# A change to a kernel

A Trainium2 kernel in raw Bass. Each change is traced through the code before it is run; then its result is given, and at the end why.

## The inputs

From the reference program:

~~~python
kernel_name = 'mk_prb_d1_jaxref_r4_a749c7'
~~~

The reference program's inputs, by name, type and shape:

~~~text
L0_attn_x: float32 [8, 512, 256]
L0_attn_Wq: float32 [256, 1024]
L0_attn_Wk: float32 [256, 1024]
L0_attn_Wv: float32 [256, 1024]
L0_attn_proj: float32 [64, 64]
L0_attn_Wo: float32 [1024, 256]
L0_attn_bo: float32 [256]
L0_ffn_g1: float32 [256]
L0_ffn_g2: float32 [256]
L0_ffn_wq: float32 [256, 256]
L0_ffn_wk: float32 [256, 64]
L0_ffn_wv: float32 [256, 64]
L0_ffn_wo: float32 [256, 256]
L0_ffn_gate: float32 [256, 4]
L0_ffn_w1: float32 [4, 256, 768]
L0_ffn_w2: float32 [4, 768, 256]
L0_ffn_w3: float32 [4, 256, 768]
~~~

## The kernel

This version passes the check below. Parts that the changes do not touch are left out, as marked.

~~~python
from contextlib import ExitStack
import concourse.bass as bass
from concourse import mybir
F32 = mybir.dt.float32
F32R = mybir.dt.float32r
BF16 = mybir.dt.bfloat16
ALU = mybir.AluOpType
ACT = mybir.ActivationFunctionType
AX = mybir.AxisListType.X
P = 128
B, S, D = 8, 512, 256
NJ = S // P
KT = D // P
LN_EPS = 1e-5
RMS_EPS = 1.1920928955078125e-07
LIN_EPS = 1e-6
NH, NKV, HD = 16, 4, 16
NU = NH // 2
NQ = NH // 4
PARTS_Q = ((0, 0), (16, 1), (48, 0))
PARTS_K = ((0, 0), (16, 0), (48, 1))
SHIFT_ROW = 32
P_OFF = (0, 512, 1024, 896)
# ... lines 24 to 29 stand in the diff
    def __init__(self, sem, per):
        self.sem, self.per, self.b, self.k = sem, per, 0, 0
    def start(self, b):
        self.b, self.k = b, 0
    def link(self, eng, ins):
        self.k += 1
        assert self.k <= self.per, "more steps than counted"
        ins.then_inc(self.sem, 1)
        eng.wait_ge(self.sem, self.b * self.per + self.k)
    def end(self):
        assert self.k == self.per, (self.k, self.per)
def first(b):
    return isinstance(b, int) and b == 0
def mm3(nc, out, lh, ll, rh, rl, start, stop):
    nc.tensor.matmul(out, lh, rh, start=start, stop=False)
    nc.tensor.matmul(out, lh, rl, start=False, stop=False)
    return nc.tensor.matmul(out, ll, rh, start=False, stop=stop)
def softmax_attention(nc, x, g1, wq, wk, wv, wo, ident_d, mask_d, cos_d, sin_d, qk_d, y2_d):
# ... lines 48 to 50 left out
    with ExitStack() as ctx:
        def sb(name, shape, dt=F32):
            return ctx.enter_context(nc.sbuf_tensor(name, shape, dt))
        def sem(name):
            return ctx.enter_context(nc.semaphore(name))
        ident = sb("ident", [P, P])
# ... lines 57 to 62 left out
        WQ, WK, WV = 2 * D, 4 * 64, NKV * HD
        wA = [sb(f"wA{i}", [P, KT, WQ + WK + WV], F32R) for i in range(2)]
# ... lines 65 to 81 left out
        qs = [sb(f"qs{i}", [P, NU, S], F32R) for i in range(2)]
# ... lines 83 to 93 left out
        ps = ctx.enter_context(nc.psum_tensor("ps", [P, 8, 512], F32))
        FRONT, MAXB, EXPB, PVB, TAILB = 0, 1, 4, 6, 7
        consts_loaded = sem("consts_loaded")
        weights_loaded = sem("weights_loaded")
        pool_prep = Steps(sem("pool_prep_step"), 1)
        dve_prep = Steps(sem("dve_prep_step"), 3)
        weights_ready = sem("weights_ready")
        zeros_ready = sem("zeros_ready")
# ... lines 102 to 106 left out
        ln_steps = Steps(sem("ln_step"), 6)
# ... lines 108 to 111 left out
        parts_steps = Steps(sem("parts_step"), 6)
# ... lines 113 to 183 left out
        def load_stacks(sp, f, e, par, half):
# ... lines 185 to 188 left out
            elif first(f):
                sp.wait_ge(zeros_ready, 1)
            if half == 0:
                sp.wait_ge(parts_stored, 16 * 3 * (f + 1))
            sp.dma_start(q[SHIFT_ROW:SHIFT_ROW + 65:64, us, :],
                         zrow[:].broadcast_to([2, NU // 2, S])).then_inc(stacked[half], 16)
# ... lines 195 to 201 left out
        def pe_part(pe, f, m, e, t, par):
            for what, n, k in order(f, m, e, t):
                if what == "front":
                    bank = ps[:, FRONT, :]
# ... lines 206 to 251 left out
                elif what == "exp":
# ... lines 253 to 257 left out
                    at = 0
# ... lines 259 to 266 left out
                elif what == "pv":
# ... lines 268 to 272 left out
                    for i in range(NJ):
                        w = S - i * P
                        for s in range(4):
                            last = nc.tensor.matmul(ps[32 * s:32 * s + 32, PVB, i * P:], v32[1 - par][:, i, n, :],
                                                    prob[:, n % 2, s, P_OFF[i]:P_OFF[i] + w],
                                                    start=(i == 0), stop=(i == NJ - 1),
                                                    tile_position=(0, 32 * s))
# ... lines 280 to 305 left out
        def act_part(act, f, m, e, t, par):
            for what, n, k in order(f, m, e, t):
                if what == "front" and n < KT:
                    act.wait_ge(front_psum, NF * f + n + 1)
                    nc.scalar.copy(xrT[0][:, n, :], ps[:, FRONT, :]).then_inc(front_hi, 1)
# ... lines 311 to 324 left out
                elif what == "pv":
# ... lines 326 to 328 left out
                    nc.scalar.copy(oT[:, n % 2, :], ps[:, PVB, :]).then_inc(pv_evac, 1)
                elif what == "tail" and n < KT:
                    act.wait_ge(tail_psum, NT * t + n + 1)
                    nc.scalar.copy(o2T[0][:, n, :], ps[:, TAILB, :]).then_inc(tail_hi, 1)
        def dve_part(dve, f, m, e, t, par):
# ... lines 334 to 338 left out
            for what, n, k in order(f, m, e, t):
                bank = ps[:, FRONT, :]
                if what == "stats":
# ... lines 342 to 354 left out
                    nc.vector.tensor_scalar(vin[:, 1, :], vt[:], RMS_EPS, None, ALU.add).then_inc(stats_ready, 1)
                elif what == "rows":
# ... lines 357 to 359 left out
                    for j in range(NJ):
                        nc.vector.tensor_scalar(xr[:, j, :], x_sb[:, j, :], mv[:, j, 0:1], sc[:, j:j + 1],
                                                ALU.subtract, ALU.mult).then_inc(xr_ready, 1)
                elif what == "front":
                    if n < KT:
                        dve.wait_ge(front_hi, KT * f + n + 1)
                        nc.vector.tensor_tensor(xrT[1][:, n, :], bank, xrT[0][:, n, :].bitcast(F32),
                                                ALU.subtract).then_inc(front_evac, 1)
                    elif n < 8:
# ... lines 369 to 372 left out
                        nc.vector.tensor_tensor((rs if rot else rc)[:, T, :], bank, (sin if rot else cos)[:],
                                                ALU.mult).then_inc(front_evac, 1)
# ... lines 375 to 394 left out
                elif what == "ot":
                    dve.wait_ge(ot_psum, NQ * e + n + 1)
                    o = ps[:, TAILB, :].rearrange("p (j s c) -> p j s c", j=NJ, s=4)
                    nc.vector.reciprocal(rsum[:], o[:, :, :, HD]).then_inc(ot_recip, 1)
                    dve.wait_ge(ot_recip, NQ * e + n + 1)
                    nc.vector.tensor_tensor(on2[:, :, n * 64:(n + 1) * 64].rearrange("p j (s c) -> p j s c", s=4),
                                            o[:, :, :, 0:HD], rsum[:].unsqueeze(3).broadcast_to([P, NJ, 4, HD]),
                                            ALU.mult).then_inc(ot_evac, 1)
                elif what == "tail":
                    if n < KT:
                        dve.wait_ge(tail_hi, KT * t + n + 1)
                        nc.vector.tensor_tensor(o2T[1][:, n, :], ps[:, TAILB, :], o2T[0][:, n, :].bitcast(F32),
                                                ALU.subtract).then_inc(tail_evac, 1)
# ... lines 408 to 414 left out
        def pool_part(pool, f, m, e, t, par):
            if f is None:
                return
            if not first(f):
# ... lines 419 to 424 left out
            for T in range(3):
                pool.wait_ge(front_evac, NF * f + 2 * T + 4)
                if T == 0 and not first(f):
                    pool.wait_ge(parts_stored, 16 * 3 * f)
                parts_steps.link(pool, nc.gpsimd.tensor_tensor(qk[:, 0, T, :], rc[:, T, :], rs[:, T, :], ALU.add))
                parts_steps.link(pool, nc.gpsimd.tensor_tensor(rc[:, T, :], rc[:, T, :], rs[:, T, :], ALU.add))
                nc.gpsimd.tensor_tensor(qk[:, 1, T, :], rc[:, T, :], qk[:, 0, T, :].bitcast(F32),
                                        ALU.subtract).then_inc(parts_ready, 1)
            parts_steps.end()
# ... lines 434 to 447 left out
        def _(sp):
            sp.dma_start(ident[:], ident_d).then_inc(consts_loaded, 16)
            sp.dma_start(mask, mask_d).then_inc(consts_loaded, 16)
            sp.dma_start(cos[:], cos_d).then_inc(consts_loaded, 16)
            sp.dma_start(sin[:], sin_d).then_inc(consts_loaded, 16)
            sp.dma_start(g1c[:], g1.rearrange("(k p) -> p k", p=P), allow_slow_non_contiguous=True).then_inc(consts_loaded, 16)
            sp.dma_start(raw[:, :, 0:D], wq.rearrange("(k p) n -> p k n", p=P)).then_inc(weights_loaded, 16)
            sp.dma_start(raw[:, :, D:D + WV], wk.rearrange("(k p) n -> p k n", p=P)).then_inc(weights_loaded, 16)
            sp.dma_start(raw[:, :, D + WV:D + 2 * WV], wv.rearrange("(k p) n -> p k n", p=P)).then_inc(weights_loaded, 16)
# ... lines 457 to 460 left out
        def _(pe):
            pe.wait_ge(consts_loaded, 16 * 5)
            nc.tensor.transpose(ps[:, TAILB, 0:P], mask, ident[:]).then_inc(mask_turned, 1)
            pe.wait_ge(weights_ready, 2)
            pe.wait_ge(zeros_ready, 1)
# ... lines 466 to 470 left out
        def _(pool):
            nc.gpsimd.memset(mhalf[:], -0.5)
            for i in range(2):
                nc.gpsimd.memset(v32[i][:], 0.0)
                nc.gpsimd.memset(qs[i][:].bitcast(F32), 0.0)
                nc.gpsimd.memset(kp[i][:].bitcast(F32), 0.0)
            nc.gpsimd.memset(negm[:], 0.0)
            pool_prep.link(pool, nc.gpsimd.memset(zrow[:], 0.0))
            for i in range(2):
                last = nc.gpsimd.memset(v32[i][:, :, :, HD:HD + 1], 1.0)
            last.then_inc(zeros_ready, 1)
            program(pool, pool_part)
        @block.vector
        def _(dve):
            dve.wait_ge(consts_loaded, 16 * 5)
            nc.vector.tensor_copy(identb[:], ident[:])
# ... lines 487 to 490 left out
            for kt in range(KT):
                ins = nc.vector.tensor_scalar(raw[:, kt, 0:D + 2 * WV], raw[:, kt, 0:D + 2 * WV],
                                              g1c[:, kt:kt + 1], None, ALU.mult)
            dve_prep.link(dve, ins)
# ... lines 495 to 498 left out
            for kt in range(KT):
                qv = raw[:, kt, 0:D].rearrange("p (h c) -> p h c", c=HD)
                kv = raw[:, kt, D:D + WV].rearrange("p (h c) -> p h c", c=HD)
                nc.vector.tensor_copy(hi[:, kt, 0:D], raw[:, kt, 0:D])
                nc.vector.tensor_copy(hi[:, kt, WQ + WK:], raw[:, kt, D + WV:D + 2 * WV])
                for src, at, n in ((qv, D, D), (kv, WQ + P, WV), (kv, WQ + P + WV, WV)):
                    dst = hi[:, kt, at:at + n].rearrange("p (h c) -> p h c", c=HD)
                    nc.vector.tensor_scalar(dst[:, :, 0:8], src[:, :, 8:16], -1.0, None, ALU.mult)
                    nc.vector.tensor_copy(dst[:, :, 8:16], src[:, :, 0:8])
                for at in (WQ, WQ + WV):
                    nc.vector.tensor_copy(hi[:, kt, at:at + WV], raw[:, kt, D:D + WV])
            dve_prep.link(dve, nc.vector.tensor_copy(wO[0][:], on2[:, 0:KT, :]))
            for kt in range(KT):
                h32 = hi[:, kt, :].bitcast(F32)
                qv = raw[:, kt, 0:D].rearrange("p (h c) -> p h c", c=HD)
                kv = raw[:, kt, D:D + WV].rearrange("p (h c) -> p h c", c=HD)
                for src, at, n in ((raw[:, kt, 0:D], 0, D), (raw[:, kt, D:D + WV], WQ, WV),
                                   (raw[:, kt, D:D + WV], WQ + WV, WV), (raw[:, kt, D + WV:D + 2 * WV], WQ + WK, WV)):
                    nc.vector.tensor_tensor(lo[:, kt, at:at + n], src, h32[:, at:at + n], ALU.subtract)
                for src, at, n in ((qv, D, D), (kv, WQ + P, WV), (kv, WQ + P + WV, WV)):
                    dst = lo[:, kt, at:at + n].rearrange("p (h c) -> p h c", c=HD)
                    h = h32[:, at:at + n].rearrange("p (h c) -> p h c", c=HD)
                    nc.vector.scalar_tensor_tensor(out=dst[:, :, 0:8], in0=src[:, :, 8:16], scalar=-1.0, in1=h[:, :, 0:8],
                                                   op0=ALU.mult, op1=ALU.subtract)
                    nc.vector.tensor_tensor(dst[:, :, 8:16], src[:, :, 0:8], h[:, :, 8:16], ALU.subtract)
            dve_prep.link(dve, nc.vector.tensor_tensor(wO[1][:], on2[:, 0:KT, :], wO[0][:].bitcast(F32), ALU.subtract))
            dve.wait_ge(zeros_ready, 1)
# ... lines 526 to 531 left out
def linear_attention(nc, x, wq, wk, wv, proj, wo, bo, ident_d, sel_d, y2_d, z_d, r1_d):
# ... lines 533 to 535 left out
    with ExitStack() as ctx:
        def sb(name, shape, dt=F32):
            return ctx.enter_context(nc.sbuf_tensor(name, shape, dt))
        def sem(name):
            return ctx.enter_context(nc.semaphore(name))
        ident = sb("ident2", [P, P])
# ... lines 542 to 544 left out
        WQ, WK, WV = ([sb(f"{n}{i}", [P, KT, INNER], F32R) for i in range(2)] for n in ("WQ", "WK", "WV"))
# ... lines 546 to 550 left out
        vin = sb("vin2", [P, NJ])
        inv = sb("inv2", [P, NJ])
        xb = sb("xb", [P, NJ, D])
# ... lines 554 to 576 stand in the diff
        turned = sem("w_turned")
        turned_copied = sem("w_turned_copied")
        folded = sem("w_folded")
        hi_made = sem("w_hi_made")
        lo_made = sem("w_lo_made")
# ... lines 582 to 587 stand in the diff
        stats_ready = sem("stats2_ready")
        roots_ready = sem("roots2_ready")
        ln_steps = Steps(sem("ln2_step"), 2)
# ... lines 591 to 593 left out
        xb_ready = sem("xb_ready")
        ring_psum = sem("ring_psum")
        t_hi = sem("t_hi")
# ... lines 597 to 610 stand in the diff
        qs_hi = sem("qs_hi")
        qs_lo = sem("qs_lo")
        kw_psum = sem("kw_psum")
        kw_hi = sem("kw_hi")
        kw_lo = sem("kw_lo")
        y_psum = sem("y_psum")
        y_evac = sem("y_evac")
# ... lines 618 to 625 stand in the diff
            if u < 0:
                eng.wait_ge(ring_evac_dve, NRD * base + KT + u + 1)
            elif u < 16 and u % 4 >= 2:
                eng.wait_ge(ring_evac_act, NRA * base + 2 * (u // 4) + u % 4 - 1)
            elif u < 16:
# ... lines 631 to 633 left out
        def pe_turn(pe, n):
            for kt in range(KT):
                if not first(n):
# ... lines 637 to 639 left out
                for j in range(NJ):
                    last = nc.tensor.transpose(ps[:, RING + kt, j * P:(j + 1) * P], xn[:, j, kt * P:(kt + 1) * P], ident[:])
                last.then_inc(ring_psum, 1)
        def pe_out(pe, e, j):
            if j == 0:
                pe.wait_ge(qs_lo, NP_ * (e + 1))
                pe.wait_ge(kw_lo, NKW * (e + 1))
            elif j == 2:
                pe.wait_ge(y_evac, 2 * e + 1)
            for p in range(NP_):
                l = [QS[i][:, p, j * P:(j + 1) * P] for i in range(2)]
# ... lines 651 to 661 stand in the diff
            if p < 2:
                pe.wait_ge(kw_lo, NKW * (e + 1) - 1 + p)
            else:
                pe.wait_ge(qs_ready, NP_ * e + p - 1)
            nc.tensor.matmul(ps[:, DB + p % 2, :], SEL[:, p, :], rdT[:], start=True, stop=True).then_inc(spread_psum, 1)
        def pe_part(pe, b, n):
            pe.wait_ge(ring_evac_dve, NRD * b + KT)
            for u in range(16):
                j, w, half = u // 4, (WK, WK, WV, WV)[u % 4], u % 2
                ring_free(pe, b, u)
                for kt in range(KT):
                    l = [xnT[i][:, kt, j * P:(j + 1) * P] for i in range(2)]
                    r = [w[i][:, kt, half * 512:(half + 1) * 512] for i in range(2)]
                    last = mm3(nc, ps[:, RING + u % 2, :], *l, *r, kt == 0, kt == KT - 1)
# ... lines 676 to 686 stand in the diff
                ring_free(pe, b, 16 + p)
                for kt in range(KT):
                    l = [WQ[i][:, kt, p * P:(p + 1) * P] for i in range(2)]
                    last = mm3(nc, ps[:, RING + p % 2, :], *l, xnT[0][:, kt, :], xnT[1][:, kt, :], kt == 0, kt == KT - 1)
                last.then_inc(ring_psum, 1)
            def kw(i):
                if i == 0:
                    pe.wait_ge(kv_lo, 2 * (b + 1))
                if i >= 2:
                    pe.wait_ge(kw_lo, NKW * b + i - 1)
                elif not first(b):
                    pe.wait_ge(qs_ready, NP_ * b - 1 + i)
                for a in range(2):
                    p = 2 * i + a
                    last = mm3(nc, ps[:, DB + i % 2, a * D:(a + 1) * D], KV[0][:, p, :], KV[1][:, p, :],
                               WO[0][:, p, :], WO[1][:, p, :], True, True)
                last.then_inc(kw_psum, 1)
# ... lines 704 to 737 stand in the diff
                pe_out(pe, e, j)
        def act_turn(act, n):
# ... lines 740 to 755 stand in the diff
                    if not first(b):
# ... lines 757 to 780 stand in the diff
            for j in range(NJ):
                last = nc.vector.bn_stats(st[:, j, :], xn[:, j, :])
            ln_steps.link(dve, last)
# ... lines 784 to 786 left out
            ln_steps.link(dve, last)
            nc.vector.tensor_scalar(vin[:], mv[:, :, 1:2].rearrange("p j o -> p (j o)"), LN_EPS, None,
                                    ALU.add).then_inc(stats_ready, 1)
            ln_steps.end()
        def dve_xn(dve, n):
            dve.wait_ge(roots_ready, n + 1)
            for j in range(NJ):
                nc.vector.tensor_scalar(xn[:, j, :], xn[:, j, :], mv[:, j, 0:1], inv[:, j:j + 1],
                                        ALU.subtract, ALU.mult).then_inc(xn_ready, 1)
        def dve_r1(dve, n):
            dve.wait_ge(xn_ready, NJ * (n + 1))
            dve.wait_ge(y2_loaded, 16 * (n + 1))
            nc.vector.tensor_tensor(r1[:], r1[:], xn[:], ALU.add).then_inc(r1_ready, 1)
        def dve_turn(dve, n):
            for kt in range(KT):
                dve.wait_ge(t_hi, KT * n + kt + 1)
                nc.vector.tensor_tensor(xnT[1][:, kt, :], ps[:, RING + kt, :], xnT[0][:, kt, :].bitcast(F32),
                                        ALU.subtract).then_inc(ring_evac_dve, 1)
        def dve_z(dve, e, i):
            dve.wait_ge(y_psum, NJ * e + 2 * i + 2)
            dve.wait_ge(xb_ready, e + 1)
            nc.vector.tensor_tensor(xb[:, 2 * i:2 * i + 2, :], ps[:, YB, :].rearrange("p (j d) -> p j d", j=2),
                                    xb[:, 2 * i:2 * i + 2, :], ALU.add).then_inc(y_evac, 1)
        def dve_scale(dve, e, p):
            dve.wait_ge(spread_psum, NP_ * e + p + 1)
# ... lines 812 to 818 stand in the diff
            for j in range(NJ):
                for h in range(2):
                    dve.wait_ge(ring_psum, NR * b + KT + 4 * j + h + 1)
                    nc.vector.tensor_scalar(kf[:, j, h * 512:(h + 1) * 512], ps[:, RING + h, :], 0.0, LIN_EPS,
                                            ALU.max, ALU.add).then_inc(ring_evac_dve, 1)
# ... lines 824 to 834 stand in the diff
                    dve.wait_ge(den_psum, b)
                dve.wait_ge(ring_psum, NR * b + KT + 16 + p + 1)
                nc.vector.tensor_scalar(qf[:, p, :], ps[:, RING + p % 2, :], 0.0, LIN_EPS,
                                        ALU.max, ALU.add).then_inc(ring_evac_dve, 1)
            def kw(i):
                dve.wait_ge(kw_hi, NKW * b + i + 1)
                nc.vector.tensor_tensor(KW[1][:, 2 * i:2 * i + 2, :], ps[:, DB + i % 2, :].rearrange("p (a d) -> p a d", a=2),
# ... lines 842 to 871 stand in the diff
                dve_z(dve, e, i)
        def pool_norm(pool, n):
            pool.wait_ge(stats_ready, n + 1)
            nc.gpsimd.tensor_tensor(inv[:], vin[:], mhalf[:], ALU.pow).then_inc(roots_ready, 1)
        def pool_bias(pool, b):
            pool.wait_ge(xb_loaded, 16 * (b + 1))
            nc.gpsimd.tensor_tensor(xb[:], xb[:], bob[:].unsqueeze(1).broadcast_to([P, NJ, D]),
                                    ALU.add).then_inc(xb_ready, 1)
        def pool_load(pool, n):
            if not first(n):
# ... lines 882 to 884 left out
        def pool_part(pool, b, n):
            if n is not None:
                pool_load(pool, n)
            if not first(b):
# ... lines 889 to 892 left out
        def pool_low(pool, e):
            for p in range(NP_):
                pool.wait_ge(qs_hi, NP_ * e + p + 1)
                nc.gpsimd.tensor_tensor(QS[1][:, p, :], qs[:, p % NQR, :], QS[0][:, p, :].bitcast(F32),
                                        ALU.subtract).then_inc(qs_lo, 1)
        def sync_load(sp, n):
            if not first(n):
                sp.wait_ge(r1_stored, 16 * n)
            sp.dma_start(r1[:], y2_v[n]).then_inc(y2_loaded, 16)
        def sync_part(sp, b, n):
# ... lines 903 to 906 left out
            if not first(b):
# ... lines 908 to 917 left out
            part(eng, B - 1, None)
        block = ctx.enter_context(nc.Block())
        @block.sync
# ... lines 921 to 933 stand in the diff
            sync_load(sp, 0)
            program(sp, sync_part)
# ... lines 936 to 939 left out
        def _(pe):
            pe.wait_ge(consts_loaded, 16 * 5)
            for i in range(2):
                pe.wait_ge(w_loaded, 16 * 4)
                for p in range(NP_):
                    for kt in range(KT):
                        c = p * D + kt * P
                        last = nc.tensor.transpose(ps[:, c // 512, c % 512:c % 512 + P],
                                                   kf[:, 2 * i + kt, p * P:(p + 1) * P], ident[:])
# ... lines 949 to 952 left out
                for kt in range(KT):
                    for p in range(NP_):
                        c = p * P
                        last = nc.tensor.matmul(ps[:, 4 + 2 * kt + c // 512, c % 512:c % 512 + P],
                                                qf[:, p // 2, (p % 2) * D + kt * P:(p % 2) * D + (kt + 1) * P], pblk[:],
# ... lines 958 to 964 stand in the diff
            pe_finish(pe, B - 1)
# ... lines 966 to 972 stand in the diff
                act.wait_ge(turned, i + 1)
                if i:
                    act.wait_ge(folded, 1)
                nc.scalar.copy(qf[:, 0:4, :], ps[:, 0:4, :]).then_inc(turned_copied, 1)
                act.wait_ge(folded, i + 1)
                for kt in range(KT):
                    nc.scalar.copy(w[0][:, kt, :].rearrange("p (b n) -> p b n", b=2),
# ... lines 980 to 986 stand in the diff
        @block.gpsimd
        def _(pool):
            nc.gpsimd.memset(pblk[:], 0.0).then_inc(pblk_zero, 1)
            nc.gpsimd.memset(mhalf[:], -0.5).then_inc(mhalf_ready, 1)
            pool.wait_ge(mhalf_ready, 1)
# ... lines 992 to 999 stand in the diff
            program(pool, pool_part)
# ... lines 1001 to 1018 stand in the diff
                    last = nc.vector.tensor_tensor(w[1][:, kt, :].rearrange("p (b n) -> p b n", b=2),
                                                   ps[:, 4 + 2 * kt:6 + 2 * kt, :],
                                                   w[0][:, kt, :].rearrange("p (b n) -> p b n", b=2).bitcast(F32),
                                                   ALU.subtract)
# ... lines 1023 to 1029 left out
def experts(nc, g2, gate, w1, w2, w3, ident_d, z_d, r1_d, out):
# ... lines 1031 to 1033 left out
    with ExitStack() as ctx:
        def sb(name, shape, dt=F32):
            return ctx.enter_context(nc.sbuf_tensor(name, shape, dt))
        def sem(name):
            return ctx.enter_context(nc.semaphore(name))
        ident = sb("ident3", [P, P])
# ... lines 1040 to 1068 left out
        ps = ctx.enter_context(nc.psum_tensor("ps3", [P, 8, 512], F32))
        YB = 4
        consts_loaded = sem("consts3_loaded")
        w_loaded = [sem(f"w3_loaded{i}") for i in range(3)]
        hi_steps = Steps(sem("w3_hi"), 3 * NE)
        w_split = sem("w3_split")
        gate_steps0 = Steps(sem("gate_prep"), 2)
        zeros_ready = sem("zeros3_ready")
        r1_loaded = sem("r1_loaded")
        z_loaded = sem("z_loaded")
        n_steps = Steps(sem("norm3_step"), 3)
# ... lines 1080 to 1087 left out
        gate_steps = Steps(sem("gate_step"), 10)
# ... lines 1089 to 1100 left out
        def pe_turn(pe, n):
            if not first(n):
                pe.wait_ge(h_ready, NH_ * n)
            pe.wait_ge(xf_ready, NJ * (n + 1))
            for kt in range(KT):
                for j in range(NJ):
                    last = nc.tensor.transpose(ps[:, kt, j * P:(j + 1) * P], xf[:, j, kt * P:(kt + 1) * P], ident[:])
# ... lines 1108 to 1116 left out
        def pe_part(pe, b, n):
            def hidden(i):
# ... lines 1119 to 1121 left out
                elif i == 1:
# ... lines 1123 to 1125 left out
                for w, bank in ((W1, 2 * (i % 2)), (W3, 2 * (i % 2) + 1)):
                    for kt in range(KT):
                        l = [w[h][:, e, kt, m * P:(m + 1) * P] for h in range(2)]
                        last = mm3(nc, ps[:, bank, :], *l, xfT[0][:, kt, :], xfT[1][:, kt, :], kt == 0, kt == KT - 1)
                last.then_inc(ab_psum, 1)
            def down(i):
                e, m = divmod(i, NM)
                pe.wait_ge(h_lo, NH_ * b + i + 1)
                if m == 0 and not (first(b) and e == 0):
                    pe.wait_ge(y_evac, NE * b + e)
                for j in range(NJ):
                    l = [hT[h][:, i % NHR, j * P:(j + 1) * P] for h in range(2)]
                    last = mm3(nc, ps[:, YB + j, 0:D], *l, W2[0][:, e, m, :], W2[1][:, e, m, :], m == 0, m == NM - 1)
# ... lines 1139 to 1149 left out
        def act_turn(act, n):
            for kt in range(KT):
                act.wait_ge(xt_psum, KT * n + kt + 1)
                nc.scalar.copy(xfT[0][:, kt, :], ps[:, kt, :]).then_inc(xt_hi, 1)
# ... lines 1154 to 1156 left out
        def act_part(act, b, n):
            for i in range(NH_ + 1):
# ... lines 1159 to 1165 left out
                if i:
# ... lines 1167 to 1172 left out
                    nc.scalar.copy(hT[0][:, k % NHR, :], h32[:, k % 2, :]).then_inc(h_hi, 1)
# ... lines 1174 to 1176 left out
        def dve_norm(dve, n):
# ... lines 1178 to 1188 left out
            nc.vector.scalar_tensor_tensor(out=ms[:], in0=ms[:], scalar=RMS_EPS, in1=var,
                                           op0=ALU.add, op1=ALU.add).then_inc(ms_ready, 1)
# ... lines 1191 to 1194 left out
            for j in range(NJ):
                nc.vector.tensor_scalar(xf[:, j, :], r1[:, j, :], inv[:, j:j + 1], None, ALU.mult).then_inc(xf_ready, 1)
        def dve_turn(dve, n):
            for kt in range(KT):
                dve.wait_ge(xt_hi, KT * n + kt + 1)
                nc.vector.tensor_tensor(xfT[1][:, kt, :], ps[:, kt, :], xfT[0][:, kt, :].bitcast(F32),
                                        ALU.subtract).then_inc(xt_lo, 1)
        def dve_gate(dve, n):
# ... lines 1203 to 1209 left out
            nc.vector.tensor_tensor(lg[:], lg[:], wide(lmax[:]), ALU.subtract).then_inc(lmax_ready, 1)
# ... lines 1211 to 1228 left out
            nc.vector.tensor_tensor(comb[:], comb[:], wide(lsum[:]), ALU.mult).then_inc(comb_ready, 1)
            s.end()
        comb_ready = sem("comb_ready")
        def dve_part(dve, b, n):
            def weigh(e):
# ... lines 1234 to 1239 left out
                for j in range(NJ):
                    last = nc.vector.scalar_tensor_tensor(out=acc[:, j, :], in0=ps[:, YB + j, 0:D], scalar=comb[:, j, e:e + 1],
                                                          in1=acc[:, j, :], op0=ALU.mult, op1=ALU.add)
                last.then_inc(y_evac, 1)
            for i in range(NH_):
# ... lines 1245 to 1247 left out
                elif not first(b):
                    dve.wait_ge(h_lo, NH_ * b - 1 + i)
                nc.vector.tensor_tensor(h32[:, i % 2, :], sl[:, i % 2, :], ps[:, 2 * (i % 2) + 1, :],
                                        ALU.mult).then_inc(h_ready, 1)
# ... lines 1252 to 1263 left out
        def pool_part(pool, b, n):
            if n is not None:
                pool_load(pool, n)
            for i in range(NH_):
                pool.wait_ge(h_hi, NH_ * b + i + 1)
                nc.gpsimd.tensor_tensor(hT[1][:, i % NHR, :], h32[:, i % 2, :], hT[0][:, i % NHR, :].bitcast(F32),
                                        ALU.subtract).then_inc(h_lo, 1)
# ... lines 1271 to 1274 left out
        def pool_acc(pool, n):
            pool.wait_ge(z_loaded, 16 * (n + 1))
            pool.wait_ge(r1_loaded, 16 * (n + 1))
            nc.gpsimd.tensor_tensor(acc, acc, r1, ALU.add).then_inc(acc_ready, 1)
        def pool_load(pool, n):
            if not first(n):
# ... lines 1281 to 1299 left out
        def _(sp):
            sp.dma_start(ident[:], ident_d).then_inc(consts_loaded, 16)
            sp.dma_start(g2c[:], g2.rearrange("(k p) -> p k", p=P), allow_slow_non_contiguous=True).then_inc(consts_loaded, 16)
            sp.dma_start(graw[:], gate.rearrange("(k p) e -> p k e", p=P)).then_inc(consts_loaded, 16)
# ... lines 1304 to 1313 left out
        def _(pe):
            pe.wait_ge(consts_loaded, 16 * 3)
# ... lines 1316 to 1325 left out
        def _(pool):
            nc.gpsimd.memset(mhalf[:], -0.5).then_inc(zeros_ready, 1)
            pool.wait_ge(zeros_ready, 1)
# ... lines 1329 to 1334 left out
        def _(dve):
            nc.vector.memset(over[:], 0.0)
            dve.wait_ge(consts_loaded, 16 * 3)
            for kt in range(KT):
                last = nc.vector.tensor_scalar(G[0][:, kt, :], graw[:, kt, :], g2c[:, kt:kt + 1], None, ALU.mult)
            gate_steps0.link(dve, last)
            for kt in range(KT):
                last = nc.vector.scalar_tensor_tensor(out=G[1][:, kt, :], in0=graw[:, kt, :], scalar=g2c[:, kt:kt + 1],
                                                      in1=G[0][:, kt, :].bitcast(F32), op0=ALU.mult, op1=ALU.subtract)
            gate_steps0.link(dve, last)
            for i, (e, k) in enumerate(CH):
                dve.wait_ge(w_loaded[i % 3], 16 * (i // 3 + 1))
                if k < 2:
                    w = (W1, W3)[k]
                    src = chunk(i).rearrange("p (k n) -> p k n", n=HID)
                    for kt in range(KT):
                        last = nc.vector.tensor_scalar(w[0][:, e, kt, :], src[:, kt, :], g2c[:, kt:kt + 1], None, ALU.mult)
                    hi_steps.link(dve, last)
                    for kt in range(KT):
                        last = nc.vector.scalar_tensor_tensor(out=w[1][:, e, kt, :], in0=src[:, kt, :],
                                                              scalar=g2c[:, kt:kt + 1], in1=w[0][:, e, kt, :].bitcast(F32),
                                                              op0=ALU.mult, op1=ALU.subtract)
                else:
                    src = chunk(i).rearrange("p (k n) -> p k n", n=D)
                    hi_steps.link(dve, nc.vector.tensor_copy(W2[0][:, e, :, :], src))
                    last = nc.vector.tensor_tensor(W2[1][:, e, :, :], src, W2[0][:, e, :, :].bitcast(F32), ALU.subtract)
# ... lines 1361 to 1368 left out
def build(nc, t, out):
# ... lines 1370 to 1373 left out
    softmax_attention(nc, t['L0_attn_x'], t['L0_ffn_g1'], t['L0_ffn_wq'], t['L0_ffn_wk'], t['L0_ffn_wv'],
                      t['L0_ffn_wo'], t['ident'], t['mask'], t['cos'], t['sin'], qk_d, y2_d)
    linear_attention(nc, t['L0_attn_x'], t['L0_attn_Wq'], t['L0_attn_Wk'], t['L0_attn_Wv'], t['L0_attn_proj'],
                     t['L0_attn_Wo'], t['L0_attn_bo'], t['ident'], t['sel'], y2_d, z_d, r1_d)
    experts(nc, t['L0_ffn_g2'], t['L0_ffn_gate'], t['L0_ffn_w1'], t['L0_ffn_w2'], t['L0_ffn_w3'], t['ident'],
            z_d, r1_d, out)
# ... lines 1380 to 1394 stand in the diff
    }
def kernel(**inputs):
    import numpy as np
# ... lines 1398 to 1400 left out
    arrays = {f"in_{n}": np.ascontiguousarray(inputs[n]) for n in _INS}
    arrays |= {f"in_{n}": a for n, a in constants().items()}
    t = {n[3:]: nc.dram_tensor(n, a.shape, mybir.dt.from_np(a.dtype), kind="ExternalInput").ap()
# ... lines 1404 to 1408 left out
~~~

## The check

Each version is built for the chip and then run in the instruction-level simulator with its race detector on. The run must end, and the outputs must be finite and agree with the reference within bounds. A version can fail by a data race, a semaphore race, a deadlock, NaN or inf, wrong values, a read of memory that it has not written, or a refusal by the build. The simulator fills memory that was never written with NaN and refuses most reads of bytes that still belong to an earlier tile. The race detector takes semaphore waits and drains, with what follows from them, as order. Queue order serves between TensorE's matmuls and transposes, except in the row-tile case below; on another engine it does not order a compute instruction's write after an earlier compute instruction's read, whatever the distance. It also counts as data races, when nothing orders them, two engines on one PSUM bank and 32-partition quadrant, reads included; two matmuls from different row tiles of one tiling mode into one bank and quadrant; and two Pool instructions in which different Q7 cores both read or both write the same 16 partitions, the cores being counted from each operand's start partition. A wait on an engine's compute instruction covers its earlier compute instructions. Most reads of SBUF or PSUM bytes last written under another tensor's name are refused, padding included.

## Change 1, to the kernel above

~~~diff
--- before.py
+++ after.py
@@ -24,6 +24,8 @@
 LH, LD = 16, 64
 INNER = LH * LD
 NP_ = LH // 2
+PW = 2 * LD + 1
+CT = 32
 NE, HID = 4, 768
 NM = HID // P
 class Steps:
@@ -554,23 +556,24 @@
         r1 = sb("r1", [P, NJ, D])
         xnT = [sb(f"xnT{i}", [P, KT, S], F32R) for i in range(2)]
         kf = sb("kf", [P, NJ, INNER])
-        va = sb("va", [P, NJ, INNER])
-        ones = sb("ones", [P, 1])
-        hm = sb("hm", [P, 2])
+        va = sb("va", [P, NJ, NP_, PW])
+        epsb = sb("epsb", [P, 1])
+        hm = sb("hm", [P, NP_, CT])
         SEL = sb("SEL", [P, NP_, P], F32R)
+        lowm = sb("lowm", [P, 1])
         KV = [sb(f"KV{i}", [P, NP_, P], F32R) for i in range(2)]
         KW = [sb(f"KW{i}", [P, NP_, D], F32R) for i in range(2)]
-        kss = sb("kss", [P, NP_, 2])
+        kss = sb("kss", [P, NP_, CT])
         qf = sb("qf", [P, NP_, S])
-        rd = sb("rd", [P, NJ, LH])
-        rh = sb("rh", [P, NJ, LH], F32R)
-        rdz = sb("rdz", [P, NJ, P])
         rdT = sb("rdT", [P, S], F32R)
         NQR = 4
         qs = sb("qs", [P, NQR, S])
+        kvf = qs[:, 0:2, :].rearrange("p a (q c) -> p (a q) c", c=P)
+        rd, rh = qs[:, 3, :], qs[:, 2, :].bitcast(F32R)
         QS = [sb(f"QS{i}", [P, NP_, S], F32R) for i in range(2)]
         ps = ctx.enter_context(nc.psum_tensor("ps2", [P, 8, 512], F32))
-        RING, KVB, DB, SUMB, YB = 0, 2, 4, 6, 7
+        RING, KVB, DENB, DB, YB = 0, 2, 4, 5, 7
+        NUM = [(KVB + i // 3, (i % 3) * PW) for i in range(NP_)]
         consts_loaded = sem("consts2_loaded")
         w_loaded = sem("w2_loaded")
         pblk_zero = sem("pblk_zero")
@@ -582,6 +585,7 @@
         pool_lo_made = sem("w_pool_lo_made")
         zeros_ready = sem("zeros2_ready")
         mhalf_ready = sem("mhalf2_ready")
+        ones_ready = sem("ones2_ready")
         x_loaded = sem("x2_loaded")
         y2_loaded = sem("y2_loaded")
         xb_loaded = sem("xb_loaded")
@@ -597,14 +601,15 @@
         ring_evac_dve = sem("ring_evac_dve")
         ring_evac_act = sem("ring_evac_act")
         kv_psum = sem("kv_psum")
+        kv_evac = sem("kv_evac")
+        kvt_psum = sem("kvt_psum")
         kv_hi = sem("kv_hi")
         kv_lo = sem("kv_lo")
-        sums_psum = sem("sums_psum")
         kss_ready = sem("kss_ready")
         den_psum = sem("den_psum")
-        div_steps = Steps(sem("div_step"), 3)
+        den_evac = sem("den_evac")
         rd_ready = sem("rd_ready")
-        rdt_psum = sem("rdt_psum")
+        rd_hi = sem("rd_hi")
         rdt_ready = sem("rdt_ready")
         spread_psum = sem("spread_psum")
         qs_ready = sem("qs_ready")
@@ -618,8 +623,8 @@
         z_stored = sem("z_stored")
         NR = 16 + NP_ + KT
         NRD, NRA = 8 + NP_ + KT, 8
-        DEN = 64
-        OUT_AFTER = (7, 10, 13, 15)
+        SPREAD_AFTER = range(4, 4 + NP_)
+        OUT_AFTER = range(12, 12 + NJ)
         NKW = NP_ // 2
         def ring_free(eng, base, u):
             u -= 2
@@ -651,11 +656,6 @@
                 last = mm3(nc, ps[:, YB, (j % 2) * D:(j % 2 + 1) * D], *l, KW[0][:, p, :], KW[1][:, p, :],
                            p == 0, p == NP_ - 1)
             last.then_inc(y_psum, 1)
-        def pe_turn_den(pe, e):
-            pe.wait_ge(rd_ready, e + 1)
-            for j in range(NJ):
-                last = nc.tensor.transpose(ps[:, KVB, j * P:(j + 1) * P], rdz[:, j, :], ident[:])
-            last.then_inc(rdt_psum, 1)
         def pe_spread(pe, e, p):
             if p == 0:
                 pe.wait_ge(rdt_ready, e + 1)
@@ -676,11 +676,8 @@
                 last.then_inc(ring_psum, 1)
                 if first(b):
                     continue
-                if u == 0:
-                    pe_turn_den(pe, b - 1)
-                elif u <= NP_ // 2:
-                    pe_spread(pe, b - 1, 2 * u - 2)
-                    pe_spread(pe, b - 1, 2 * u - 1)
+                if u in SPREAD_AFTER:
+                    pe_spread(pe, b - 1, SPREAD_AFTER.index(u))
                 elif u in OUT_AFTER:
                     pe_out(pe, b - 1, OUT_AFTER.index(u))
             def query(p):
@@ -704,34 +701,35 @@
             query(0)
             query(1)
             pe.wait_ge(ring_evac_dve, NRD * b + KT + 8)
-            for p in range(NP_):
-                for j in range(NJ):
-                    last = nc.tensor.matmul(ps[:, SUMB, p:p + 1], kf[:, j, p * P:(p + 1) * P], ones[:],
-                                            start=(j == 0), stop=(j == NJ - 1))
-            last.then_inc(sums_psum, 1)
             pe.wait_ge(ring_evac_act, NRA * (b + 1))
             for p in range(NP_):
+                bank, at = NUM[p]
                 for j in range(NJ):
-                    last = nc.tensor.matmul(ps[:, KVB + p // 4, (p % 4) * P:(p % 4 + 1) * P], va[:, j, p * P:(p + 1) * P],
-                                            kf[:, j, p * P:(p + 1) * P], start=(j == 0), stop=(j == NJ - 1))
+                    last = nc.tensor.matmul(ps[:, bank, at:at + PW], kf[:, j, p * P:(p + 1) * P], va[:, j, p, :],
+                                            start=(j == 0), stop=(j == NJ - 1))
             last.then_inc(kv_psum, 1)
-            for p in range(2, NP_):
+            query(2)
+            query(3)
+            pe.wait_ge(kv_evac, b + 1)
+            pe.wait_ge(kss_ready, b + 1)
+            for p in range(NP_):
+                last = nc.tensor.transpose(ps[:, KVB + p // 4, (p % 4) * P:(p % 4 + 1) * P], kvf[:, p, :], ident[:])
+            last.then_inc(kvt_psum, 1)
+            for p in range(4, NP_):
                 query(p)
             if n is not None:
                 pe_turn(pe, n)
             kw(0)
-            kw(1)
-            pe.wait_ge(kss_ready, b + 1)
             pe.wait_ge(ring_evac_dve, NRD * b + KT + 8 + NP_)
-            for j in range(NJ):
-                for p in range(NP_):
-                    last = nc.tensor.matmul(ps[:, SUMB, DEN + j * LH + 2 * p:DEN + j * LH + 2 * p + 2],
-                                            qf[:, p, j * P:(j + 1) * P], kss[:, p, :], start=True, stop=True)
+            for g in range(2):
+                for c in range(4):
+                    p = 4 * g + c
+                    last = nc.tensor.matmul(ps[CT * c:CT * c + CT, DENB, :], kss[:, p, :], qf[:, p, :],
+                                            start=(g == 0), stop=(g == 1), tile_position=(0, CT * c))
             last.then_inc(den_psum, 1)
-            kw(2)
-            kw(3)
+            for i in range(1, NKW):
+                kw(i)
         def pe_finish(pe, e):
-            pe_turn_den(pe, e)
             for p in range(NP_):
                 pe_spread(pe, e, p)
             for j in range(NJ):
@@ -740,16 +738,13 @@
             for kt in range(KT):
                 act.wait_ge(ring_psum, NR * n + kt + 1)
                 nc.scalar.copy(xnT[0][:, kt, :], ps[:, RING + kt, :]).then_inc(t_hi, 1)
-        def act_turn_den(act, e):
-            act.wait_ge(rdt_psum, e + 1)
-            nc.scalar.copy(rdT[:], ps[:, KVB, :]).then_inc(rdt_ready, 1)
         def act_high(act, e, p):
             act.wait_ge(qs_ready, NP_ * e + p + 1)
             nc.scalar.copy(QS[0][:, p, :], qs[:, p % NQR, :]).then_inc(qs_hi, 1)
-        HIGH_BEFORE = ((0, 1), (2,), (3, 4, 5, 6), (7,), (), (), (), ())
+        HIGH_BEFORE = ((), (), (0, 1), (2,), (3, 4, 5), (6,), (7,), ())
         def act_part(act, b, n):
             if not first(b):
-                act_turn_den(act, b - 1)
+                act_rd(act, b - 1)
                 act.wait_ge(kv_psum, b)
             for j in range(NJ):
                 for h in range(2):
@@ -757,24 +752,37 @@
                         for p in HIGH_BEFORE[2 * j + h]:
                             act_high(act, b - 1, p)
                     act.wait_ge(ring_psum, NR * b + KT + 4 * j + 2 + h + 1)
-                    nc.scalar.copy(va[:, j, h * 512:(h + 1) * 512], ps[:, RING + h, :]).then_inc(ring_evac_act, 1)
+                    nc.scalar.copy(va[:, j, 4 * h:4 * h + 4, 0:P],
+                                   ps[:, RING + h, :].rearrange("p (q c) -> p q c", c=P)).then_inc(ring_evac_act, 1)
             act.wait_ge(kv_psum, b + 1)
+            for bank in range(3):
+                m = min(3, NP_ - 3 * bank)
+                last = nc.scalar.copy(kvf[:, 3 * bank:3 * bank + m, :],
+                                      ps[:, KVB + bank, 0:m * PW].rearrange("p (q c) -> p q c", c=PW)[:, :, 0:P])
+            last.then_inc(kv_evac, 1)
+            act.wait_ge(kvt_psum, b + 1)
             for a in range(2):
-                nc.scalar.copy(diagonal(KV[0], a), ps_diagonal(a)).then_inc(kv_hi, 1)
+                nc.scalar.copy(diagonal(KV[0], a), diagonal(kvt, a)).then_inc(kv_hi, 1)
             if n is not None:
                 act_turn(act, n)
             for i in range(NKW):
+                if i == 1:
+                    act.wait_ge(den_psum, b + 1)
+                    nc.scalar.activation(rd, ps[:, DENB, :], ACT.Identity, bias=epsb[:]).then_inc(den_evac, 1)
                 act.wait_ge(kw_psum, NKW * b + i + 1)
                 nc.scalar.copy(KW[0][:, 2 * i:2 * i + 2, :], ps[:, DB + i % 2, :].rearrange("p (a d) -> p a d", a=2)
                                ).then_inc(kw_hi, 1)
         def act_finish(act, e):
-            act_turn_den(act, e)
+            act_rd(act, e)
             for p in range(NP_):
                 act_high(act, e, p)
+        def act_rd(act, e):
+            act.wait_ge(rd_ready, e + 1)
+            nc.scalar.copy(rh, rd).then_inc(rd_hi, 1)
+        va_k = va[:, 0:2, :, :].rearrange("p j q c -> p (j q c)")[:, 0:KT * INNER].rearrange("p (k n) -> p k n", k=KT)
+        kvt = ps[:, KVB:KVB + 2, :].rearrange("p b (q c) -> p (b q) c", c=P)
         def diagonal(t, a):
             return t[64 * a:64 * a + 64, :, LD * a:LD * a + LD]
-        def ps_diagonal(a):
-            return ps[64 * a:64 * a + 64, KVB:KVB + 2, :].rearrange("p b (q c) -> p (b q) c", c=P)[:, :, LD * a:LD * a + LD]
         def dve_stats(dve, n):
             ln_steps.start(n)
             dve.wait_ge(x_loaded, 16 * (n + 1))
@@ -812,7 +820,7 @@
             if p >= NQR:
                 dve.wait_ge(qs_lo, NP_ * e + p - NQR + 1)
             nc.vector.tensor_tensor(qs[:, p % NQR, :], ps[:, DB + p % 2, :], qf[:, p, :], ALU.mult).then_inc(qs_ready, 1)
-        SCALE_AFTER = ((), (0, 1, 2, 3, 4, 5), (6, 7), (), (), (), (), ())
+        SCALE_AFTER = ((), (), (0,), (1, 2, 3), (4,), (5, 6, 7), (), ())
         def dve_part(dve, b, n):
             if not first(b):
                 dve.wait_ge(kv_psum, b)
@@ -824,11 +832,12 @@
                     if not first(b):
                         for p in SCALE_AFTER[2 * j + h]:
                             dve_scale(dve, b - 1, p)
+                    if h and j == 0 and not first(b):
+                        dve_rd(dve, b - 1)
                 if n is not None and j:
                     (dve_stats, dve_xn, dve_r1)[j - 1](dve, n)
                 if j >= 2 and not first(b):
                     dve_z(dve, b - 1, j - 2)
-            div_steps.start(b)
             def query(p):
                 if p == 0 and not first(b):
                     dve.wait_ge(qs_ready, NP_ * b)
@@ -842,30 +851,33 @@
                                         KW[0][:, 2 * i:2 * i + 2, :].bitcast(F32), ALU.subtract).then_inc(kw_lo, 1)
             query(0)
             query(1)
-            dve.wait_ge(sums_psum, b + 1)
-            nc.vector.tensor_tensor(kss[:], hm[:].unsqueeze(1).broadcast_to([P, NP_, 2]),
-                                    ps[:, SUMB, 0:NP_].unsqueeze(2).broadcast_to([P, NP_, 2]), ALU.mult).then_inc(kss_ready, 1)
+            dve.wait_ge(kv_evac, b + 1)
+            for bank in range(3):
+                m = min(3, NP_ - 3 * bank)
+                sums = ps[:, KVB + bank, 0:m * PW].rearrange("p (q c) -> p q c", c=PW)[:, :, P:P + 1]
+                last = nc.vector.tensor_tensor(kss[:, 3 * bank:3 * bank + m, :], hm[:, 3 * bank:3 * bank + m, :],
+                                               sums.broadcast_to([P, m, CT]), ALU.mult)
+            last.then_inc(kss_ready, 1)
+            query(2)
+            query(3)
             for a in range(2):
                 dve.wait_ge(kv_hi, 2 * b + a + 1)
-                nc.vector.tensor_tensor(diagonal(KV[1], a), ps_diagonal(a), diagonal(KV[0], a).bitcast(F32),
+                nc.vector.tensor_tensor(diagonal(KV[1], a), diagonal(kvt, a), diagonal(KV[0], a).bitcast(F32),
                                         ALU.subtract).then_inc(kv_lo, 1)
-            for p in range(2, NP_):
+            for p in range(4, NP_):
                 query(p)
             if n is not None:
                 dve_turn(dve, n)
-            kw(0)
-            kw(1)
-            dve.wait_ge(den_psum, b + 1)
-            div_steps.link(dve, nc.vector.tensor_scalar(rd[:], ps[:, SUMB, DEN:DEN + NJ * LH].rearrange("p (j h) -> p j h", j=NJ),
-                                                        LIN_EPS, None, ALU.add))
-            div_steps.link(dve, nc.vector.reciprocal(rd[:], rd[:]))
-            div_steps.link(dve, nc.vector.tensor_copy(rh[:], rd[:]))
-            nc.vector.tensor_copy(rdz[:, :, 0:LH], rh[:].bitcast(F32))
-            nc.vector.tensor_tensor(rdz[:, :, 64:64 + LH], rd[:], rh[:].bitcast(F32), ALU.subtract).then_inc(rd_ready, 1)
-            div_steps.end()
-            kw(2)
-            kw(3)
+            for i in range(NKW):
+                kw(i)
+        def dve_rd(dve, e):
+            dve.wait_ge(den_evac, e + 1)
+            nc.vector.reciprocal(rd, rd).then_inc(rd_ready, 1)
+            dve.wait_ge(rd_hi, e + 1)
+            nc.vector.scalar_tensor_tensor(out=rdT[:], in0=rh.bitcast(F32), scalar=lowm[:, 0:1], in1=rd,
+                                           op0=ALU.mult, op1=ALU.add).then_inc(rdt_ready, 1)
         def dve_finish(dve, e):
+            dve_rd(dve, e)
             for p in range(NP_):
                 dve_scale(dve, e, p)
             for i in range(2):
@@ -921,13 +933,13 @@
         def _(sp):
             sp.dma_start(ident[:], ident_d).then_inc(consts_loaded, 16)
             sp.dma_start(bob[:], bo.rearrange("(a d) -> a d", a=1).broadcast_to([P, D])).then_inc(consts_loaded, 16)
-            sp.dma_start(qf[:, 4:6, :].rearrange("p a n -> p (a n)"), sel_d).then_inc(consts_loaded, 16)
+            sp.dma_start(qf[:, 4:7, :].rearrange("p a n -> p (a n)")[:, 0:NP_ * P + 1], sel_d).then_inc(consts_loaded, 16)
             sp.wait_ge(pblk_zero, 1)
             for a in range(2):
                 sp.dma_start(pblk[64 * a:64 * a + 64, 64 * a:64 * a + 64], proj).then_inc(consts_loaded, 16)
             for i, w in enumerate((wq, wk)):
                 sp.dma_start(kf[:, 2 * i:2 * i + 2, :], w.rearrange("(k p) n -> p k n", p=P)).then_inc(w_loaded, 16)
-            sp.dma_start(va[:, 0:KT, :],
+            sp.dma_start(va_k,
                          wv.rearrange("(k p) n -> p k n", p=P)).then_inc(w_loaded, 16)
             sp.dma_start(qs[:].rearrange("p a n -> p (a n)").rearrange("p (k n) -> p k n", k=NP_),
                          wo.rearrange("(k p) n -> p k n", p=P)).then_inc(w_loaded, 16)
@@ -958,7 +970,8 @@
                                                 start=True, stop=True)
                 last.then_inc(folded, 1)
             pe.wait_ge(lo_made, 2)
-            pe.wait_ge(zeros_ready, 2)
+            pe.wait_ge(zeros_ready, 3)
+            pe.wait_ge(ones_ready, 1)
             pe.wait_ge(pool_lo_made, 2)
             pe_turn(pe, 0)
             program(pe, pe_part)
@@ -966,7 +979,7 @@
         @block.scalar
         def _(act):
             act.wait_ge(w_loaded, 16 * 4)
-            nc.scalar.copy(WV[0][:], va[:, 0:KT, :]).then_inc(hi_made, 1)
+            nc.scalar.copy(WV[0][:], va_k).then_inc(hi_made, 1)
             nc.scalar.copy(WO[0][:], qs[:].rearrange("p a n -> p (a n)").rearrange("p (k n) -> p k n", k=NP_)
                            ).then_inc(hi_made, 1)
             for i, w in enumerate((WQ, WK)):
@@ -980,7 +993,7 @@
                                    ps[:, 4 + 2 * kt:6 + 2 * kt, :]).then_inc(hi_made, 1)
             act.wait_ge(lo_made, 2)
             act.wait_ge(pool_lo_made, 2)
-            act.wait_ge(zeros_ready, 2)
+            act.wait_ge(zeros_ready, 3)
             act_turn(act, 0)
             program(act, act_part)
             act_finish(act, B - 1)
@@ -992,8 +1005,10 @@
             pool.wait_ge(hi_made, 2)
             nc.gpsimd.tensor_tensor(WO[1][:], qs[:].rearrange("p a n -> p (a n)").rearrange("p (k n) -> p k n", k=NP_),
                                     WO[0][:].bitcast(F32), ALU.subtract).then_inc(pool_lo_made, 1)
-            nc.gpsimd.tensor_tensor(WV[1][:], va[:, 0:KT, :], WV[0][:].bitcast(F32),
+            nc.gpsimd.tensor_tensor(WV[1][:], va_k, WV[0][:].bitcast(F32),
                                     ALU.subtract).then_inc(pool_lo_made, 1)
+            pool.wait_ge(pool_lo_made, 2)
+            nc.gpsimd.memset(va[:, :, :, P:PW].rearrange("p j q c -> p (j q) c"), 1.0).then_inc(ones_ready, 1)
             pool_load(pool, 0)
             pool_norm(pool, 0)
             pool.wait_ge(consts_loaded, 16 * 5)
@@ -1001,18 +1016,23 @@
             pool_low(pool, B - 1)
         @block.vector
         def _(dve):
-            nc.vector.memset(ones[:], 1.0)
-            nc.vector.memset(hm[:], 0.0)
-            nc.vector.memset(rdz[:], 0.0).then_inc(zeros_ready, 1)
+            nc.vector.memset(epsb[:], LIN_EPS)
+            nc.vector.memset(hm[:], 0.0).then_inc(zeros_ready, 1)
             dve.wait_ge(zeros_ready, 1)
-            for a in range(2):
-                nc.vector.memset(hm[64 * a:64 * a + 64, a:a + 1], 1.0)
             for i in range(2):
-                nc.vector.tensor_copy(KV[i][:], rdz[:, 0:1, :].broadcast_to([P, NP_, P]))
+                for c in range(0, P, CT):
+                    last = nc.vector.tensor_copy(KV[i][:, :, c:c + CT], hm[:])
+            last.then_inc(zeros_ready, 1)
+            dve.wait_ge(zeros_ready, 2)
+            for g in range(2):
+                for a in range(2):
+                    r = 2 * g + a
+                    nc.vector.memset(hm[64 * a:64 * a + 64, 4 * g:4 * g + 4, r:r + CT // 2 + 1:CT // 2], 1.0)
             dve.wait_ge(consts_loaded, 16 * 5)
+            nc.vector.tensor_copy(lowm[:], qf[:, 6, 0:1])
             nc.vector.tensor_copy(SEL[:].rearrange("p q c -> p (q c)"), qf[:, 4:6, :].rearrange("p a n -> p (a n)")
                                   ).then_inc(zeros_ready, 1)
-            dve.wait_ge(zeros_ready, 2)
+            dve.wait_ge(zeros_ready, 3)
             for i, w in enumerate((WQ, WK)):
                 for kt in range(KT):
                     dve.wait_ge(hi_made, 2 + 2 * i + kt + 1)
@@ -1380,15 +1400,18 @@
 def constants():
     import numpy as np
     q, k = np.arange(P)[:, None], np.arange(P)[None, :]
-    sel = np.zeros((P, NP_, P), dtype=np.float32)
-    for h in range(LH):
-        sel[[h, LD + h], h // 2, h % 2 * LD:h % 2 * LD + LD] = 1.0
+    sel = np.zeros((P, NP_ * P + 1), dtype=np.float32)
+    for p in range(NP_):
+        for a in range(2):
+            r, c = CT * (p % 4) + 2 * (p // 4) + a, p * P + a * LD
+            sel[[r, r + CT // 2], c:c + LD] = 1.0
+    sel[np.arange(P) % CT >= CT // 2, NP_ * P] = -1.0
     inv_freq = (np.float32(1.0) / np.float32(10000.0) ** (np.arange(0, HD, 2, dtype=np.float32) / np.float32(HD)))
     angle = (np.arange(S, dtype=np.float32)[:, None] * inv_freq.astype(np.float32)[None, :]).astype(np.float32)
     angle = np.tile(np.concatenate([angle, angle], axis=-1).T, (P // HD, 1))
     return {
         'ident': np.eye(P, dtype=np.float32),
-        'sel': sel.reshape(P, NP_ * P),
+        'sel': sel,
         'mask': np.where(k > q, np.float32(-1e30), np.float32(0.0)).astype(np.float32),
         'cos': np.ascontiguousarray(np.cos(angle), dtype=np.float32),
         'sin': np.ascontiguousarray(np.sin(angle), dtype=np.float32),
~~~

### Trace

1. Hunks in order.
- Constants PW=129, CT=32.
- Buffers: va becomes [P,4,8,129]. ones, rdz, rd and rh are dropped. epsb and lowm are added. hm and kss become [P,8,32]. kvf (qs slots 0 and 1), rh (slot 2) and rd (slot 3) alias qs. Banks: RING 0-1, KVB 2-3, DENB 4, DB 5-6, YB 7. NUM puts 3,3,2 groups in banks 2,3,4.
- Semaphores: ones_ready, kv_evac, kvt_psum, den_evac and rd_hi are new. sums_psum, div_step and rdt_psum are gone.
- Schedule: spreads after u=4..11, outputs after u=12..15.
- PE: token sums ride in column 128. KV is transposed after evacuation. The denominator uses column tiles.
- ACT: new va layout, kvf copy, den evacuation, act_rd. SCALE_AFTER and HIGH_BEFORE move.
- DVE: kss per bank, dve_rd.
- Setup: sel has 1025 columns, va_k staging, zeros_ready counts to 3, Pool writes the ones.
- constants(): new row layout and the -1 column.

2. Staging. `qf[:, 4:7, :]...[:, 0:NP_ * P + 1]` takes 1025 of 1536 elements, and column 1024 is qf[:,6,0], which lowm copies. The printed fold accesses touch qf rows 0..3 only. Query(6) overwrites that row later on DVE. Is that write after read ordered? The SEL copy increments zeros_ready after the lowm copy, and DVE waits for 3, so it is. va_k needs 2048 of 2*8*129=2064 elements, which fits.

3. Ones column. Pool waits `pool_lo_made, 2` (its own reads) and earlier `hi_made, 2` (ACT's reads of va_k), then writes column 128. PE waits `ones_ready, 1`. ACT later writes only columns 0:P, after ring_psum from a PE that has already waited for ones_ready. All bytes read by the 129-column operand therefore have a writer.

4. DVE setup. hm is zeroed (1), waited for, copied into KV[0] and KV[1] in four 32-column blocks (2), waited for, then set to one. For g=1, a=1, r=3 the slice 3:20:16 gives 3 and 19. The wait for 3 covers hm, lowm and epsb. ACT's wait for 3 covers epsb before the bias read. PE waits for 3. No printed wait still assumes a total of 2.

5. KV groups. Offsets are 0,129,258 and the last end is 387, inside 512. Each p closes before the next p starts in its bank, so a first_mm clear of the bits spoils no open sum and leaves data intact, as the Trainium skill's PSUM page states. The output is [k feature, v], with sums in column 128. The transpose gives [v, k], the old orientation, so kw is unchanged in meaning.

6. Banks 2-4 in one block. ACT copies out after kv_psum and increments kv_evac. DVE waits for kv_evac before reading the sums, so the two readers do not meet in a bank. PE waits for kv_evac and kss_ready before transposing into 2-3 and before den in 4. ACT reads the transposes after kvt_psum. DVE follows half by half on kv_hi: ACT may be on partitions 64-127 while DVE is on 0-63, which are different quadrants. Next block's write to 2-3 follows kw(0)'s `kv_lo` wait. Next write to 4: does PE know ACT's den read is finished? pe_spread waits rdt_ready, which follows dve_rd's `den_evac` wait. It is ordered for every b>0.

7. Denominator. For c=0..3 and g=0,1, outputs go to partitions 32c..32c+31 of bank 4, M=32, 512 columns. The tile position's column 32c matches the output start. The four open groups are in different quadrants, so starts clear only their own. All four are one row tile, so column tiles may share the bank. g=0 fills rows 0,1,16,17 and g=1 rows 2,3,18,19; the others add zero. Unused rows become 0+1e-6, whose reciprocal is finite and meets SEL zeros.

8. Split. Rows below 16 in each 32 have lowm 0: rdT is rd rounded to F32R. Rows from 16 have -1: rd-rh. sel rows 32*(p%4)+2*(p//4)+a and +16 match kss columns 2g+a and +16. The two inputs start at partition 0, so the quadrant rule for two SBUF inputs is kept.

9. The qs alias. ACT writes kvf after `kv_psum, b+1`. PE reached that after pe_out(b-1), which waited `qs_lo` 8b, and Pool's reads followed ACT's qs_hi. All of block b-1's slot reads are finished. The rd write waits den_psum, later still. At b=0 slot users are the WO staging reads, and PE's `pool_lo_made, 2` covers them. Can dve_scale(0) overwrite kvf before the transposes finish? DVE waited kv_hi, which follows kvt_psum. Can scale(2) and scale(3) overwrite rh and rd under the rdT instruction? Same-engine order does not serve, but scale waits spread_psum, PE's spread waits rdt_ready, and rd_hi covers ACT's read. In-place reciprocal to the second read: rd_hi follows rd_ready, so the write is complete.

10. kss, rdT and qf reuse. kss is rewritten after kv_evac b+1, which lies after PE's den of b-1. rdT is rewritten after den_evac, hence after every spread of the earlier block. query(0) waits qs_ready 8b, and the shown `den_psum, b` wait remains.

11. Bank 5/6 handover. kw(0), kw(1) wait qs_ready 8b-1 and 8b, then kw_lo. Spread 0,1 wait kw_lo 4(e+1)-1 and 4(e+1), each on its matching bank. Moving kw(1) behind den does not alter this.

12. Run of a middle block for a cycle. DVE drains u=0,1, then dve_rd; ACT's act_rd needs only rd_ready. Spread 0 follows u=4; DVE scales 0. After u=5 DVE scales 1,2,3, needing PE's u=6 (frees on u=4's DVE evacuation) and u=7 (u=5's). ACT takes high 0,1 before evacuating u=6, high 2 before u=7. Scale 4 after u=8 needs low 0, available. Scales 5,6,7 after u=9 need spreads after u=9,10,11 and lows 1,2,3. High 3 comes before ACT's u=10 evacuation and needs only scale 3. u=10 and u=11 wait on DVE evacuations already made.

13. Last trips. After u=12 PE waits for low 7. High 6 precedes u=11's evacuation and high 7 follows it, needing qs_ready 8 only. It is met. dve_z(0) at the end of j=2 needs outputs after u=12 and u=13, whose ring slots ACT frees. The output after u=14 needs y_evac 2e+1, already given. dve_xn at j=2 needs Pool's root. Pool's order in block is left out, but stats come at the end of j=1, before any scale needs a low, so either order proceeds.

14. Block tail. PE: query 0,1, KV, query 2,3, transposes, query 4..7, turn, kw(0), den, kw(1..3). DVE: query 0,1, kss, 2,3, KV low, 4..7, turn, kw. ACT: kvf, KV high, turn, kw 0, den, kw 1.. . Every wait points backwards. In the finish path dve_rd precedes the scales, act_rd precedes the highs, and pe_spread waits rdt_ready.

15. Space. Dropped rdz, rd and rh give about 2.5 KiB; hm, kss and va add about 2.1 KiB. There is no growth. Each VectorE operation has at most one PSUM tensor. The transpose takes fp32 in and out. The skill does not say that fp32 column tiling is barred; it remains a small doubt.

16. Weighing: no fault was found. The riskiest new access is the qs alias, with rd and rh under dve_scale; `pe.wait_ge(rdt_ready, e + 1)` closes it, and the same chain closes bank 4. The forecast is a pass, with remaining doubt in the unseen lines and in builder treatment of the fp32 column tiles.

Verdict before the run: it passes the check (chance of passing: 84 in 100).

### Result

The version passed the check.

## Why change 1 passed

A near version failed with a data race:

~~~text
PsumBankConflict: PSUM bank conflict (core 0): Activation READ(ps2) and the earlier DVE READ(ps2) both use PSUM bank 2, partitions 0-31, and nothing orders them: the earlier instruction is DVE instruction #826 and engine Activation is only synchronized with DVE instructions through #822.
Prior Instruction I-8577 : DVE TensorTensor wait:S[kv_psum]>=1 out=[dt.float32@kss_set:[[256, 128], [1, 96]]] in=[dt.float32@hm_set:[[256, 128], [1, 96]], dt.float32@ps2_set+1152:[[4096, 128], [129, 3], [0, 32]]] op=AluOpType.mult 
Current Instruction I-8152 : ACT TensorCopy wait:S[kv_psum]>=1 out=[dt.float32@qs_set:[[2048, 128], [1, 384]]] in=[dt.float32@ps2_set+1024:[[4096, 128], [129, 3], [1, 128]]] 
~~~

From that version to this one:

~~~diff
--- before.py
+++ after.py
@@ -852,5 +852,5 @@
             query(0)
             query(1)
-            dve.wait_ge(kv_psum, b + 1)
+            dve.wait_ge(kv_evac, b + 1)
             for bank in range(3):
                 m = min(3, NP_ - 3 * bank)
~~~

The riskiest place is the moment after `kv_psum`, when two engines want banks 2, 3 and 4. ScalarE copies columns 0 to 127 of each 129-wide group into `kvf`, and VectorE reads column 128 for `kss`. The columns are disjoint, but the banks and partitions are the same.

The line that keeps this right is `dve.wait_ge(kv_evac, b + 1)`. `kv_evac` is incremented by the last of ScalarE's three copies, and that wait covers the earlier two.

In the near version VectorE waited for `kv_psum, b + 1`, as ScalarE does. Its message names that pair. The DVE TensorTensor reads `ps2_set+1152` with steps `[129, 3]` and writes 96 `kss` elements. The ACT TensorCopy reads `ps2_set+1024` and writes 384 elements of `qs_set`. Both wait on `S[kv_psum]>=1`, both use bank 2, and nothing orders them.

The rule is in the check's text and in the Trainium skill's PSUM page: two engines on one bank and 32-partition quadrant conflict, reads included. The page reports ScalarE-read with VectorE-read colliding on silicon, so the near fault could harm a chip run wherever the two reads overlap in time; the near version itself was not run on a chip.

PE then waits for both `kv_evac` and `kss_ready` before it transposes into banks 2 and 3 and later writes the denominators into bank 4.

The trace in hindsight. The forecast was right. Step 6 decided it: it says VectorE waits for `kv_evac` before reading the sums, "so the two readers do not meet in a bank", which is exactly what the near version lacked. Step 16 ranked the `qs` alias as riskiest, while the near run broke at the banks; the trace had closed both.



The pass settles that the build and simulator accept the fp32 column tiles with `tile_position=(0, CT * c)`, the doubt left in step 15; their behaviour on a chip is not run. Step 13 left Pool's order within a block open because its lines are left out; the simulator met no deadlock there.

To carry over. When a change packs results for two evacuating engines into one PSUM bank and 32-partition quadrant, check that one engine's read is ordered after the other's, as here by a wait on its evacuation semaphore, and not only after the matmul, even where both only read and their columns are disjoint.
